# Final expert combine spread over three engines: read-back of the expert outputs in two-tile pieces on two DMA queues, gating on VectorE and ScalarE, last add on GpSimd

A Trainium2 kernel in raw Bass, reviewed for correctness before it was run.

## The reference

~~~python
import numpy as np
import jax
import jax.numpy as jnp
def _softmax(x, axis=-1):
    return jax.nn.softmax(x, axis=axis)
def _gelu(x):
    return jax.nn.gelu(x, approximate=True)
def _silu(x):
    return jax.nn.silu(x)
def _sigmoid(x):
    return jax.nn.sigmoid(x)
def _layernorm(x, axis=-1, eps=1e-05):
    m = jnp.mean(x, axis=axis, keepdims=True)
    v = jnp.var(x, axis=axis, keepdims=True)
    return (x - m) / jnp.sqrt(v + eps)
def _scatter_add(tgt, idx, src, axis=0):
    return tgt.at[idx].add(src)
def _segment_sum(src, seg, n):
    return jax.ops.segment_sum(src, seg, n)
kernel_name = 'mk_xattn_ffn_d1_seqx_r8_110481'
def setup_inputs(seed: int=0):
    np.random.seed(seed)
    _w = jnp.asarray
    def _rec_inputs():
        import jax
        import jax.numpy as jnp
        _rk = jax.random.key(seed)
        x = -0.0005207 + 1.001 * jax.random.normal(jax.random.fold_in(_rk, 1), (2, 512, 128), jnp.float32)
        _lenS = 512 - jax.random.randint(jax.random.fold_in(_rk, 7), (2,), 0, max(1, 512 // 4) + 1, jnp.int32)
        _lenS2 = 77 - jax.random.randint(jax.random.fold_in(_rk, 8), (2,), 0, max(1, 77 // 4) + 1, jnp.int32)
        _ctx_1024P = jax.random.normal(jax.random.fold_in(_rk, 11), (2, 16, 128), jnp.float32)
        _ctx_1024c = jax.random.dirichlet(jax.random.fold_in(_rk, 511), 0.3 * jnp.ones((16,), jnp.float32), (2, 77))
        _ctx_1024t = jnp.einsum('bsk,bkd->bsd', _ctx_1024c, _ctx_1024P)
        _ctx_1024t = _ctx_1024t * jax.lax.rsqrt(jnp.mean(jnp.square(_ctx_1024t)) + 1e-12) * 0.953939
        ctx_1024 = 4.13588e-05 + 0.999923 * (_ctx_1024t + 0.3 * jax.random.normal(jax.random.fold_in(_rk, 611), (2, 77, 128), jnp.float32))
        return (x, ctx_1024)
    x, ctx_1024 = _rec_inputs()
    def _L0_xattn_setup():
        import jax, jax.numpy as jnp
        import numpy as np
        DIM = 128
        DIM_CTX = 128
        DIM_HEAD = 64
        HEADS = 16
        INNER = DIM_HEAD * HEADS
        EPS = 1e-05
        def _split_heads(t):
            b, n, _ = t.shape
            return t.reshape(b, n, HEADS, DIM_HEAD).transpose(0, 2, 1, 3)
        key = jax.random.key(seed)
        ks = jax.random.split(key, 6)
        b, n, m = (2, 128, 512)
        x = jax.random.normal(ks[0], (b, n, DIM), dtype=jnp.float32)
        context = jax.random.normal(ks[1], (b, m, DIM_CTX), dtype=jnp.float32)
        W_q = jax.random.normal(ks[2], (DIM, INNER), dtype=jnp.float32) * DIM ** (-0.5)
        W_kv = jax.random.normal(ks[3], (DIM_CTX, 2 * INNER), dtype=jnp.float32) * DIM_CTX ** (-0.5)
        W_out = jax.random.normal(ks[4], (INNER, DIM), dtype=jnp.float32) * INNER ** (-0.5)
        ln_gamma = jnp.ones((DIM,), dtype=jnp.float32)
        ln_beta = jnp.zeros((DIM,), dtype=jnp.float32)
        return {'x': x, 'context': context, 'W_q': W_q, 'W_kv': W_kv, 'W_out': W_out, 'ln_gamma': ln_gamma, 'ln_beta': ln_beta}
    _L0_xattn_all = _L0_xattn_setup()
    _L0_xattn_in = {k: v for k, v in _L0_xattn_all.items() if k in ('W_q', 'W_kv', 'W_out', 'ln_gamma', 'ln_beta')}
    del _L0_xattn_all
    def _L0_ffn_setup():
        import jax, jax.numpy as jnp
        import numpy as np
        D_MODEL = 128
        D_FF = 512
        NUM_EXPERTS = 8
        TOP_K = 2
        key = jax.random.key(seed)
        ks = jax.random.split(key, 9)
        s = 0.02
        x = jax.random.normal(ks[0], (2, 256, D_MODEL), dtype=jnp.float32)
        Wg = jax.random.normal(ks[1], (D_MODEL, NUM_EXPERTS), dtype=jnp.float32) * s
        bg = jnp.zeros((NUM_EXPERTS,), dtype=jnp.float32)
        W1 = jax.random.normal(ks[2], (NUM_EXPERTS, D_MODEL, D_FF), dtype=jnp.float32) * s
        b1 = jnp.zeros((NUM_EXPERTS, D_FF), dtype=jnp.float32)
        W3 = jax.random.normal(ks[3], (NUM_EXPERTS, D_MODEL, D_FF), dtype=jnp.float32) * s
        b3 = jnp.zeros((NUM_EXPERTS, D_FF), dtype=jnp.float32)
        W2 = jax.random.normal(ks[4], (NUM_EXPERTS, D_FF, D_MODEL), dtype=jnp.float32) * s
        b2 = jnp.zeros((NUM_EXPERTS, D_MODEL), dtype=jnp.float32)
        return {'x': x, 'Wg': Wg, 'bg': bg, 'W1': W1, 'b1': b1, 'W3': W3, 'b3': b3, 'W2': W2, 'b2': b2}
    _L0_ffn_all = _L0_ffn_setup()
    _L0_ffn_in = {k: v for k, v in _L0_ffn_all.items() if k in ('Wg', 'bg', 'W1', 'b1', 'W3', 'b3', 'W2', 'b2')}
    del _L0_ffn_all
    return {'x': x, 'ctx_1024': ctx_1024, 'L0_xattn_W_q': _L0_xattn_in['W_q'], 'L0_xattn_W_kv': _L0_xattn_in['W_kv'], 'L0_xattn_W_out': _L0_xattn_in['W_out'], 'L0_xattn_ln_gamma': _L0_xattn_in['ln_gamma'], 'L0_xattn_ln_beta': _L0_xattn_in['ln_beta'], 'L0_ffn_Wg': _L0_ffn_in['Wg'], 'L0_ffn_bg': _L0_ffn_in['bg'], 'L0_ffn_W1': _L0_ffn_in['W1'], 'L0_ffn_b1': _L0_ffn_in['b1'], 'L0_ffn_W3': _L0_ffn_in['W3'], 'L0_ffn_b3': _L0_ffn_in['b3'], 'L0_ffn_W2': _L0_ffn_in['W2'], 'L0_ffn_b2': _L0_ffn_in['b2']}
def reference(x, ctx_1024, L0_xattn_W_q, L0_xattn_W_kv, L0_xattn_W_out, L0_xattn_ln_gamma, L0_xattn_ln_beta, L0_ffn_Wg, L0_ffn_bg, L0_ffn_W1, L0_ffn_b1, L0_ffn_W3, L0_ffn_b3, L0_ffn_W2, L0_ffn_b2):
    import jax
    import jax.numpy as jnp
    def _L0_xattn_ref(x, context, W_q, W_kv, W_out, ln_gamma, ln_beta):
        import jax, jax.numpy as jnp
        import numpy as np
        DIM = 128
        DIM_CTX = 128
        DIM_HEAD = 64
        HEADS = 16
        INNER = DIM_HEAD * HEADS
        EPS = 1e-05
        def _split_heads(t):
            b, n, _ = t.shape
            return t.reshape(b, n, HEADS, DIM_HEAD).transpose(0, 2, 1, 3)
        scale = DIM_HEAD ** (-0.5)
        mu = jnp.mean(x, axis=-1, keepdims=True)
        var = jnp.mean(jnp.square(x - mu), axis=-1, keepdims=True)
        xn = (x - mu) * jax.lax.rsqrt(var + EPS) * ln_gamma + ln_beta
        q = _split_heads(xn @ W_q) * scale
        kv = context @ W_kv
        k, v = jnp.split(kv, 2, axis=-1)
        k = _split_heads(k)
        v = _split_heads(v)
        sim = jnp.einsum('bhid,bhjd->bhij', q, k)
        attn = jax.nn.softmax(sim, axis=-1)
        out = jnp.einsum('bhij,bhjd->bhid', attn, v)
        b_, h_, n_, d_ = out.shape
        out = out.transpose(0, 2, 1, 3).reshape(b_, n_, h_ * d_)
        return out @ W_out
    def _L0_ffn_ref(x, Wg, bg, W1, b1, W3, b3, W2, b2):
        import jax, jax.numpy as jnp
        import numpy as np
        D_MODEL = 128
        D_FF = 512
        NUM_EXPERTS = 8
        TOP_K = 2
        logits = x @ Wg + bg
        probs = jax.nn.softmax(logits, axis=-1)
        top_v, top_i = jax.lax.top_k(probs, TOP_K)
        top_v = top_v / (top_v.sum(axis=-1, keepdims=True) + 1e-06)
        onehot = jax.nn.one_hot(top_i, NUM_EXPERTS, dtype=x.dtype)
        combine = jnp.einsum('bsk,bske->bse', top_v, onehot)
        out = jnp.zeros_like(x)
        for e in range(NUM_EXPERTS):
            h = jax.nn.silu(x @ W1[e] + b1[e]) * (x @ W3[e] + b3[e])
            out = out + combine[..., e:e + 1] * (h @ W2[e] + b2[e])
        return out
    x = x + _L0_xattn_ref(_layernorm(x, axis=-1), ctx_1024, L0_xattn_W_q, L0_xattn_W_kv, L0_xattn_W_out, L0_xattn_ln_gamma, L0_xattn_ln_beta)
    x = x + _L0_ffn_ref(_layernorm(x, axis=-1), L0_ffn_Wg, L0_ffn_bg, L0_ffn_W1, L0_ffn_b1, L0_ffn_W3, L0_ffn_b3, L0_ffn_W2, L0_ffn_b2)
    return x
_drawn_inputs = setup_inputs
def setup_inputs(seed=0):
    import zlib
    import numpy as np
    out = dict(_drawn_inputs(seed))
    spreads = {'L0_xattn_ln_gamma': (1.0, 0.2),
     'L0_xattn_ln_beta': (0.0, 0.285),
     'L0_ffn_bg': (0.0, 0.1),
     'L0_ffn_b1': (0.0, 0.8),
     'L0_ffn_b3': (0.0, 0.8),
     'L0_ffn_b2': (0.0, 0.517)}
    factors = {'L0_ffn_W1': 7.125, 'L0_ffn_W3': 7.068, 'L0_ffn_W2': 6.473}
    for name, (base, spread) in spreads.items():
        noise = np.random.default_rng([zlib.crc32(name.encode()), seed]).standard_normal(out[name].shape)
        drawn = base * np.exp(spread * noise) if base else spread * noise
        out[name] = jnp.asarray(drawn.astype(out[name].dtype))
    for name, factor in factors.items():
        out[name] = (out[name] * factor).astype(out[name].dtype)
    return out
~~~

## The kernel before

This version passed the check below.

Parts that the change does not touch are left out, as marked.

~~~python
from contextlib import ExitStack
import concourse.bass as bass
from concourse import mybir
F32 = mybir.dt.float32
F32R = mybir.dt.float32r
F16 = mybir.dt.float16
I32 = mybir.dt.int32
U32 = mybir.dt.uint32
ALU = mybir.AluOpType
ACT = mybir.ActivationFunctionType
AX = mybir.AxisListType
P = 128
BANK = 512
EPS = 1e-5
HALF_ROOT = -0.5
ROUND_128 = 1.5 * 2.0 ** 30
def build(nc, x, ctx_in, w_q, w_kv, w_out, gamma, beta, w_g, b_g, w_1, b_1, w_3, b_3, w_2, b_2, out):
    B, S, D = x.shape
    M = ctx_in.shape[1]
    INNER = w_q.shape[1]
    DH = 64
    H = INNER // DH
    PAIRS = H // 2
    E = w_1.shape[0]
    FF = w_1.shape[2]
    FC = FF // P
    T = B * S // P
    TB = S // P
    HM = H * M
    CH = -(-HM // P)
    N = B * S
    SCALE = DH ** -0.5
    assert D == P and TB * P == BANK and E == 8
    ctx = ExitStack()
    with ctx:
        def sb(name, shape, dt=F32):
            return ctx.enter_context(nc.sbuf_tensor(name, shape, dt))
        def sem(name):
            return ctx.enter_context(nc.semaphore(name))
        psum = ctx.enter_context(nc.psum_tensor("psum", [P, 8, BANK], F32))
        NT = (2 * N - E) // P + E
        K = 2
        PAD_ROW = N
        ROWS = 2 * N + P
# ... lines 45 to 65 left out
        VECS = 2
# ... lines 67 to 82 left out
        NP_ = 4
# ... lines 84 to 125 left out
        shifted = sb("shifted", [P, T, E])
        expo = sb("expo", [P, T, E])
        zsum = sb("zsum", [P, T])
        den = sb("den", [P, T])
        gate_w = sb("gate_w", [P, T, K])
        w13 = sb("w13", [P, E, 2, FF])
        w2 = sb("w2", [P, E, FC, P])
        y_back = sb("y_back", [P, K, T, P])
        xf_dram = nc.dram_tensor("xf_scratch", [ROWS, P], F32, kind="Internal")
        y_dram = nc.dram_tensor("y_scratch", [ROWS + NT * P, P], F32, kind="Internal")
        GR = 16
        YR = 6
# ... lines 138 to 144 left out
        xg = g_room[:, 0:GR * P].rearrange("p (n d) -> p n d", n=GR)
        y_sb = xnT[:, 0:YR, :]
        ld = {n: sem("ld_" + n) for n in ("x0", "x1", "ctx", "wq", "wk", "wv", "wout", "router", "vecs", "experts", "bias")}
        ident_ok = sem("ident_ok")
# ... lines 149 to 168 left out
        G = len(groups)
# ... lines 170 to 179 left out
        idx_ok = sem("idx_ok")
        eid_ok = sem("eid_ok")
        row_ok = sem("row_ok")
        r_dve = sem("r_dve")
        zero_ok = sem("zero_ok")
        ones_ok = sem("ones_ok")
        xf_st = sem("xf_st")
        xg_ok = [sem(f"xg_ok{n}") for n in range(GR)]
        y_st = [sem(f"y_st{n}") for n in range(YR)]
        xt_mm = sem("xt_mm")
        xt_ok = sem("xt_ok")
        up_mm = sem("up_mm")
        pre_ok = sem("pre_ok")
        silu_ok = sem("silu_ok")
        h_ok = sem("h_ok")
        ht_mm = sem("ht_mm")
        ht_ok = sem("ht_ok")
        y_mm = sem("y_mm")
        y_ok = sem("y_ok")
        shift_ok = sem("shift_ok")
        expo_ok = sem("expo_ok")
        back = [sem(f"back{n}") for n in range(B)]
        half_sum = sem("half_sum")
        o_ok = sem("o_ok")
        stored = sem("stored")
        PER = BANK // (B * M)
        kv_groups = [range(i, min(i + PER, PAIRS)) for i in range(0, PAIRS, PER)]
        h_groups = [(par, g) for g in kv_groups for par in range(2)]
        def head_cols(a, par, g):
            return a[:, :, (par * PAIRS + g.start) * M:(par * PAIRS + g.stop) * M]
        def bank_heads(bank, g):
            return bank[:, 0:len(g) * B * M].rearrange("p (b n) -> p b n", b=B)
        plan = [("ctxT", 0)] + [("kT", i) for i in range(len(kv_groups))] + [("wqT", i) for i in range(PAIRS // 4)]
        plan += [("vecs", 0)]
        plan += [("g", 0), ("g", 1), ("xnT", 0)] + [("g", i) for i in range(2, len(h_groups))] + [("xnT", 1)]
        xn_tiles = [range(0, 1), range(1, TB), range(TB, T)]
        emptied_by = {"ctxT": "a", "vecs": "a", "wqT": "a", "kT": "a", "g": "ad", "xnT": "a"}
        PB = 8
        def empties(n, who):
            return sum(who in emptied_by[k] for k, _ in plan[:n + 1])
        place = {key: n for n, key in enumerate(plan)}
        EARLY_VO = 2
        LEAD = 4
        LAG_T = 3
        halves = [range(0, TB), range(TB, T)]
        norms = [halves[0], halves[0], halves[1], halves[1], *groups]
        normed_by = [sum(len(g) for g in norms[:n + 1]) for n in range(len(norms))]
# ... lines 227 to 232 left out
            if t != T - 2:
                stage += [("y", t)]
        slot = {key: n for n, key in enumerate(stage)}
        OWN = {("voT", 4): 3, ("voT", 5): 4}
        bank_of, before, rotation = {}, {}, [7, 6]
        for key in stage:
            bank_of[key] = OWN[key] if key in OWN else rotation[0]
            if key not in OWN:
                rotation.reverse()
            before[key] = next((k for k in stage[:slot[key]][::-1] if bank_of[k] == bank_of[key]), None)
        XFT_BANK = [0, 2, 0, 2]
        LG_BANK = [1, 3, 1, 3]
        RANK_BANK, IDX_BANK = 4, 5
        def y_bank(t):
            return psum[:, IDX_BANK, 0:P] if t == T - 2 else stage_bank(("y", t))[:, 0:P]
        OUT_PARTS = [slice(0, 2), slice(2, 4), slice(4, 6), slice(6, 8)]
        assert T == 8
        def stage_bank(key):
            return psum[:, bank_of[key], :]
        def rows(c):
            return min(P, HM - c * P)
        block = ctx.enter_context(nc.Block())
        @block.sync
        def _(sp):
            x_v = x.rearrange("b (t p) d -> p (b t) d", p=P)
            sp.dma_start(x_sb[:, 0:TB, :], x_v[:, 0:TB, :]).then_inc(ld["x0"], 16)
            sp.dma_start(wkv_sb[:, 0:INNER], w_kv[:, 0:INNER]).then_inc(ld["wk"], 16)
            row = 0
            for src in (gamma.rearrange("(o p) -> o p", o=1), beta.rearrange("(o p) -> o p", o=1)):
                sp.dma_start(vec_rows[row:row + src.shape[0], :], src).then_inc(ld["vecs"], 16)
                row += src.shape[0]
            sp.dma_start(wkv_sb[:, INNER:2 * INNER], w_kv[:, INNER:2 * INNER]).then_inc(ld["wv"], 16)
            sp.dma_start(wout_sb, w_out.rearrange("(c p) d -> p c d", p=P)).then_inc(ld["wout"], 16)
            sp.dma_start(wg_sb[:, :], w_g[:, :]).then_inc(ld["router"], 16)
            sp.dma_start(bg_sb[:, :], b_g.partition_broadcast(P)).then_inc(ld["router"], 16)
            for e in range(E):
                sp.dma_start(w13[:, e, 0, :], w_1[e:e + 1, :, :].rearrange("a k n -> (a k) n")).then_inc(ld["experts"], 16)
                sp.dma_start(w13[:, e, 1, :], w_3[e:e + 1, :, :].rearrange("a k n -> (a k) n")).then_inc(ld["experts"], 16)
                sp.dma_start(w2[:, e, :, :], w_2[e:e + 1, :, :].rearrange("a (c k) n -> k (a c) n", k=P)).then_inc(ld["experts"], 16)
            sp.wait_ge(zero_ok, 1)
            sp.dma_start(xf_dram[PAD_ROW:PAD_ROW + P, :], zero_rows[:, :]).then_inc(xf_st, 16)
            sp.wait_ge(st_free, slot[("vo", len(vo_groups) - 1)] + 1)
            for a, src in enumerate((b_1, b_3)):
                sp.dma_start(early[:, a * E * FF:(a + 1) * E * FF],
                             src.rearrange("e f -> (e f)").partition_broadcast(P)).then_inc(ld["bias"], 16)
            sp.dma_start(early[:, 2 * E * FF:2 * E * FF + E * P],
                         b_2.rearrange("e d -> (e d)").partition_broadcast(P)).then_inc(ld["bias"], 16)
            for n, g in enumerate(groups):
                sp.wait_ge(ln_out, 2 * T + g.stop)
                for k in range(K):
                    row = k * (N + P) + g.start * P
                    sp.dma_start(xf_dram[row:row + len(g) * P, :].rearrange("(t p) d -> p t d", p=P),
                                 xf[:, g.start:g.stop, :]).then_inc(xf_st, 16)
            for s in range(YR):
                sp.wait_ge(y_st[s], 16 * len(range(s, NT, YR)))
            for b in range(B):
                for k in range(K):
                    row = k * (N + P) + b * BANK
                    sp.dma_start(y_back[:, k, b * TB:(b + 1) * TB, :],
                                 y_dram[row:row + BANK, :].rearrange("(t p) d -> p t d", p=P)).then_inc(back[b], 16)
            out_v = out.rearrange("b (t p) d -> p (b t) d", p=P)
            for n, tiles in enumerate(OUT_PARTS):
                sp.wait_ge(o_ok, tiles.stop)
                sp.dma_start(out_v[:, tiles, :], xn[:, tiles, :]).then_inc(stored, 16)
            sp.wait_ge(stored, 16 * len(OUT_PARTS))
        @block.gpsimd
        def _(pool):
            pool.memset(ident[:, :], 0.0).then_inc(ident_z, 1)
            pool.wait_ge(ident_z, 1)
            pool.affine_select(out=ident[:, :], in_=ident[:, :], compare_op=ALU.not_equal, fill=1.0,
                               base=0, pattern=[[-1, P]], channel_multiplier=1).then_inc(ident_ok, 1)
            pool.memset(neg_half[:, :], HALF_ROOT).then_inc(const_ok, 1)
            pool.memset(lower[:, :, :], 1.0).then_inc(const_ok, 1)
            pool.memset(before_me[:, :], 1.0).then_inc(const_ok, 1)
            pool.memset(count_init[:, :], 0.0).then_inc(const_ok, 1)
            pool.memset(zero_rows[:, :], 0.0).then_inc(zero_ok, 1)
            def other_constants():
                pool.wait_ge(const_ok, 4)
                pool.affine_select(out=lower[:, :, :], in_=lower[:, :, :], compare_op=ALU.is_gt, fill=0.0,
                                   base=0, pattern=[[1, E], [-1, E]], channel_multiplier=0).then_inc(const_ok, 1)
                pool.affine_select(out=before_me[:, :], in_=before_me[:, :], compare_op=ALU.is_gt, fill=0.0,
# ... lines 314 to 328 left out
            def rstd_step(n):
                tiles = slice(norms[n].start, norms[n].stop)
                pool.wait_ge(ln_mv, normed_by[n])
                pool.tensor_scalar(rstd[:, tiles], mv[:, tiles, 1], EPS, None, ALU.add).then_inc(ln_pool, 1)
                pool.wait_ge(ln_pool, 2 * n + 1)
                pool.tensor_tensor(rstd[:, tiles], rstd[:, tiles], neg_half[:, tiles], ALU.pow).then_inc(ln_pool, 1)
# ... lines 335 to 338 left out
            def add_x(t):
                pool.wait_ge(st_free, slot[("y", t)] + 1)
                pool.tensor_tensor(x2[:, t, :], x_sb[:, t, :], xf[:, t, :], ALU.add).then_inc(x2_ok, 1)
            for t in range(T):
                if t >= LAG_T:
                    add_x(t - LAG_T)
                if t - LAG_T == TB - 1:
                    rstd_step(4)
                pool.wait_ge(s_rcp, t + 1)
                pool.tensor_tensor(prob[:, t % NP_, :].rearrange("p (h m) -> p h m", h=H),
                                   prob[:, t % NP_, :].rearrange("p (h m) -> p h m", h=H),
                                   rowsum[:, t, :].rearrange("p (h o) -> p h o", o=1).broadcast_to([P, H, M]),
                                   ALU.mult).then_inc(s_norm, 1)
                if t == 0:
                    second = slice(TB, T)
                    pool.wait_ge(st_free, slot[("xnT", 2)] + 1)
                    pool.tensor_scalar(xn_hi[:, second, :], xnT[:, second, :], 1.0, 1.0, ALU.mult, ALU.mult).then_inc(xn_split, 1)
                    pool.wait_ge(xn_split, 1)
                    pool.tensor_tensor(xn_lo[:, second, :], xnT[:, second, :], xn_hi[:, second, :].bitcast(F32),
# ... lines 358 to 361 left out
            def gather(j):
                if j == 0:
                    pool.wait_ge(idx_ok, 1)
                    pool.wait_ge(xf_st, 16 * (1 + K * G))
                elif j >= GR:
                    pool.wait_ge(xt_mm, j - GR + 1)
                pool.indirect_dma_start(xg[:, j % GR, :], None, xf_dram[:, :],
                                        bass.IndirectOffsetOnAxis(ap=idx[:, j:j + 1], axis=0)).then_inc(xg_ok[j % GR], 16)
            def scatter(j):
                pool.wait_ge(y_ok, j + 1)
                if j == 0:
                    pool.wait_ge(row_ok, 1)
                pool.indirect_dma_start(y_dram[:, :], bass.IndirectOffsetOnAxis(ap=out_row[:, j:j + 1], axis=0),
                                        y_sb[:, j % YR, :], None).then_inc(y_st[j % YR], 16)
            AHEAD = 8
            for j in range(AHEAD):
                gather(j)
            for j in range(NT):
                if j + AHEAD < NT:
                    gather(j + AHEAD)
                scatter(j)
        @block.scalar
        def _(act):
            act.dma_start(ctx_sb[:, :, :], ctx_in.rearrange("b m d -> m b d")).then_inc(ld["ctx"], 16)
            act.dma_start(x_sb[:, TB:T, :], x.rearrange("b (t p) d -> p (b t) d", p=P)[:, TB:T, :]).then_inc(ld["x1"], 16)
            act.dma_start(wq_sb, w_q[:, :]).then_inc(ld["wq"], 16)
            def empty_xnT(n, bank):
                tiles = slice(xn_tiles[n].start, xn_tiles[n].stop)
                for dst in (xn_hi, xnT) if n < 2 else (xnT,):
                    ins = act.activation(dst[:, tiles, :], bank[:, 0:len(xn_tiles[n]) * P].rearrange("p (a d) -> p a d", d=P),
                                         ACT.Identity, scale=gamma_sb, bias=beta_sb)
                return ins
            for n, (kind, i) in enumerate(plan):
                bank = psum[:, n % PB, :]
                act.wait_ge(pre_mm, n + 1)
                if kind == "ctxT":
                    ins = act.activation(ctxT[:, :], bank[:, 0:B * M], ACT.Copy)
                elif kind == "vecs":
                    ins = act.activation(vecs[:, :], bank[:, 0:VECS], ACT.Copy)
                elif kind == "wqT":
                    ins = act.activation(wqT[:, 4 * i:4 * i + 4, :], bank.rearrange("p (a d) -> p a d", d=P), ACT.Copy)
                elif kind == "kT":
                    g = kv_groups[i]
                    ins = act.activation(kT[:, g.start:g.stop, :],
                                         bank[:, 0:len(g) * B * M].rearrange("p (a m) -> p a m", a=len(g)), ACT.Copy)
                elif kind == "xnT":
                    if i == 0:
                        act.wait_ge(pre_act, place[("vecs", 0)] + 1)
                    ins = empty_xnT(i, bank)
                else:
                    par, g = h_groups[i]
                    ins = act.activation(head_cols(g_hi, par, g), bank_heads(bank, g), ACT.Copy, scale=SCALE)
                ins.then_inc(pre_act, 1)
            def empty_stage(key, dst, src):
                act.wait_ge(st_mm, slot[key] + 1)
                act.activation(dst, src, ACT.Copy).then_inc(st_free, 1)
            def empty_xfT(n):
                g = groups[n]
                act.wait_ge(xft_mm, n + 1)
                act.activation(xfT[:, 0:len(g) * P], psum[:, XFT_BANK[n], 0:len(g) * P], ACT.Copy).then_inc(xft_ok, 1)
            def exps(t):
                act.wait_ge(s_sub, t + 1)
# ... lines 424 to 428 left out
            for i, (par, g) in enumerate(h_groups):
                act.wait_ge(st_mm, slot[("voT", i)] + 1)
                act.activation(head_cols(voT, par, g), bank_heads(stage_bank(("voT", i)), g), ACT.Copy).then_inc(st_free, 1)
                if i == 1:
                    exps(1)
            def empty_chunks(key, g, dst):
                full = [c for c in g if rows(c) == P]
                src = stage_bank(key).rearrange("p (a d) -> p a d", d=P)
                ins = act.activation(dst[:, full[0]:full[-1] + 1, :], src[:, 0:len(full), :], ACT.Copy)
                if len(full) < len(g):
                    c = g[-1]
                    ins = act.activation(dst[0:rows(c), c, :], src[0:rows(c), len(full), :], ACT.Copy)
                ins.then_inc(st_free, 1)
            act.wait_ge(st_mm, slot[("xnT", 2)] + 1)
# ... lines 443 to 462 left out
            act.wait_ge(shift_ok, 1)
            act.activation(expo[:, :, :], shifted[:, :, :], ACT.Exp).then_inc(expo_ok, 1)
            act.preload_act_table(ACT.Silu)
            def expert_xT(j):
                act.wait_ge(xt_mm, j + 1)
                if j >= 2:
                    act.wait_ge(up_mm, j - 1)
                act.activation(xt[:, j % 2, :], psum[:, 6, 0:P], ACT.Copy).then_inc(xt_ok, 1)
            expert_xT(0)
            for j in range(NT + 1):
                if j + 1 < NT:
                    expert_xT(j + 1)
                if j < NT:
                    act.wait_ge(pre_ok, j + 1)
                    if j >= 2:
                        act.wait_ge(h_ok, j - 1)
                    act.activation(silu[:, j % 2, :], pre[:, j % 3, 0, :], ACT.Silu).then_inc(silu_ok, 1)
                if j >= 1:
                    act.wait_ge(ht_mm, j)
                    if j >= 3:
                        act.wait_ge(y_mm, j - 2)
                    act.activation(hT[:, (j - 1) % 2, :, :], psum[:, 4 + (j - 1) % 2, :].rearrange("p (c d) -> p c d", c=FC),
                                   ACT.Copy).then_inc(ht_ok, 1)
        @block.vector
        def _(dve):
            def copy_bank(n, kind, i):
                bank = psum[:, n % PB, :]
                dve.wait_ge(pre_mm, n + 1)
                par, g = h_groups[i]
                dve.wait_ge(pre_act, empties(n, "a"))
                dve.scalar_tensor_tensor(
                    out=head_cols(g_lo, par, g), in0=bank_heads(bank, g), scalar=SCALE,
                    in1=head_cols(g_hi, par, g).bitcast(F32), op0=ALU.mult, op1=ALU.subtract).then_inc(pre_dve, 1)
            stat = [0]
            def ln_stats(src, tiles):
                for t in tiles:
                    dve.bn_stats(stats[:, t, :], src[:, t, :]).then_inc(ln_stat, 1)
                    stat[0] += 1
                for k, t in enumerate(tiles):
                    dve.wait_ge(ln_stat, stat[0] - len(tiles) + k + 1)
                    dve.bn_aggr(mv[:, t, :], stats[:, t, :]).then_inc(ln_mv, 1)
            def ln_apply(n, src, dst):
                dve.wait_ge(ln_pool, 2 * n + 2)
                for t in norms[n]:
                    dve.tensor_scalar(dst[:, t, :], src[:, t, :], mv[:, t, 0:1], rstd[:, t:t + 1],
                                      ALU.subtract, ALU.mult).then_inc(ln_out, 1)
            dve.wait_ge(ld["x0"], 16)
            ln_stats(x_sb, halves[0])
            ln_apply(0, x_sb, xn)
            dve.wait_ge(ln_out, TB)
            ln_stats(xn, halves[0])
            dve.wait_ge(ld["x1"], 16)
            ln_stats(x_sb, halves[1])
            ln_apply(1, xn, xn)
            ln_apply(2, x_sb, xn)
            for n, (kind, i) in enumerate(plan):
                if kind == "g":
                    copy_bank(n, kind, i)
                elif kind == "xnT":
                    if i == 1:
                        dve.wait_ge(ln_out, 3 * TB)
                        ln_stats(xn, halves[1])
                    tiles = slice(xn_tiles[i].start, xn_tiles[i].stop)
                    dve.wait_ge(pre_act, empties(n, "a"))
# ... lines 527 to 533 left out
            def sums(t):
                dve.wait_ge(s_exp, t + 1)
                dve.tensor_reduce(rowsum[:, t, :], heads(t), AX.X, ALU.add).then_inc(s_dve, 1)
                chain[0] += 1
                dve.wait_ge(s_dve, chain[0])
                dve.reciprocal(rowsum[:, t, :], rowsum[:, t, :]).then_inc(s_rcp, 1)
            for t in range(T):
# ... lines 541 to 546 left out
                dve.tensor_tensor(heads(t), scores(t),
                                  negmax[:, t, :].rearrange("p (h o) -> p h o", o=1).broadcast_to([P, H, M]),
                                  ALU.add).then_inc(s_sub, 1)
                if t == 0:
                    ln_apply(3, xn, xn)
                for k in {T - 3: [0], T - 2: [1], T - 1: [2, 3]}.get(t, []):
                    dve.wait_ge(x2_ok, k + 1)
                    ln_stats(x2, [k])
                if t >= 1:
                    sums(t - 1)
            ln_apply(4, x2, xf)
            sums(T - 1)
            dve.wait_ge(const_ok, 14)
            dve.wait_ge(ld["router"], 32)
            route = [0]
            def link(ins):
                ins.then_inc(r_dve, 1)
                route[0] += 1
                dve.wait_ge(r_dve, route[0])
            def late_stats(t):
                dve.wait_ge(x2_ok, t + 1)
                ln_stats(x2, [t])
            def add_direct(t):
                dve.wait_ge(*((y6_mm, 1) if t == T - 2 else (st_mm, slot[("y", t)] + 1)))
                dve.tensor_tensor(x2[:, t, :], x_sb[:, t, :], y_bank(t), ALU.add).then_inc(x2_ok, 1)
                late_stats(t)
            def top_two(n):
                g = groups[n]
                dve.wait_ge(lg_mm, n + 1)
                link(dve.tensor_tensor(lg[:, g.start:g.stop, :],
                                       psum[:, LG_BANK[n], 0:len(g) * E].rearrange("p (t e) -> p t e", e=E),
                                       bg_sb[:, :].rearrange("p (o e) -> p o e", o=1).broadcast_to([P, len(g), E]), ALU.add))
# ... lines 579 to 590 left out
                dve.tensor_tensor(sel[:, g.start:g.stop, :], mask[:, g.start:g.stop, 0, :], mask[:, g.start:g.stop, 1, :],
                                  ALU.add).then_inc(sel_ok, 1)
            def ranks(n):
                g = groups[n]
                dve.wait_ge(rk_mm, n + 1)
                for t in g:
                    ins = dve.tensor_tensor(ranked[:, t, :, :], mask[:, t, :, :],
                                            psum[:, RANK_BANK, t * E:(t + 1) * E].rearrange("p (o e) -> p o e", o=1)
                                            .broadcast_to([P, K, E]), ALU.mult)
                ins.then_inc(rk_read, 1)
                dve.wait_ge(rk_read, n + 1)
                with nc.allow_low_precision(reason="counts are whole numbers below 2048"):
                    link(dve.tensor_reduce(rank_i[:, g.start:g.stop, :], ranked[:, g.start:g.stop, :, :], AX.X, ALU.add))
                link(dve.tensor_scalar(floor_i[:, g.start:g.stop, :], rank_i[:, g.start:g.stop, :], -P, None, ALU.bitwise_and))
            def one_hots(n):
                g = groups[n]
                link(dve.tensor_tensor(q_of[:, g.start:g.stop, :], rank_i[:, g.start:g.stop, :], floor_i[:, g.start:g.stop, :],
                                       ALU.subtract))
                link(dve.tensor_tensor(val[:, g.start:g.stop, :], row_of[:, g.start:g.stop, :], q_of[:, g.start:g.stop, :],
                                       ALU.subtract))
                for t in g:
                    for k in range(K):
                        dve.tensor_scalar(perm[:, t, k, :], iota_q[:, :], q_of[:, t, k:k + 1], val[:, t, k:k + 1],
                                          ALU.is_equal, ALU.mult).then_inc(perm_ok, 1)
            late_stats(4)
            top_two(0)
            late_stats(5)
            add_direct(6)
            ln_apply(5, x2, xf)
            ranks(0)
            ln_apply(6, x2, xf)
            one_hots(0)
            add_direct(7)
            top_two(1)
            ranks(1)
            ln_apply(7, x2, xf)
            one_hots(1)
            top_two(2)
# ... lines 629 to 631 left out
            totals = psum[:, RANK_BANK, T * E:(T + 1) * E]
            link(dve.tensor_scalar(padded[:, :], totals, ROUND_128, ROUND_128, ALU.add, ALU.subtract))
            link(dve.tensor_tensor(low_pad[:, :, :], lower[:, :, :],
                                   padded[:, :].rearrange("p (o e) -> p o e", o=1).broadcast_to([P, E, E]), ALU.mult))
            link(dve.tensor_reduce(base[:, :], low_pad[:, :, :], AX.X, ALU.add))
            link(dve.tensor_tensor(based[:, :, :, :].rearrange("p t k e -> p (t k) e"),
                                   mask[:, :, :, :].rearrange("p t k e -> p (t k) e"),
                                   base[:, :].rearrange("p (o e) -> p o e", o=1).broadcast_to([P, T * K, E]), ALU.mult))
            link(dve.tensor_reduce(start_of[:, :, :], based[:, :, :, :], AX.X, ALU.add))
            link(dve.tensor_tensor(start_of[:, :, :], start_of[:, :, :], floor_i[:, :, :], ALU.add))
            dve.tensor_tensor(tile_hit[:, :, :, :].rearrange("p t k j -> p (t k) j"),
                              iota_j[:, :].rearrange("p (o j) -> p o j", o=1).broadcast_to([P, T * K, NT]),
                              start_of[:, :, :].rearrange("p t (k o) -> p (t k) o", o=1).broadcast_to([P, T * K, NT]),
                              ALU.is_equal).then_inc(hit_ok, 1)
            dve.tensor_tensor(shifted[:, :, :], top_v[:, :, :], top_v[:, :, 0:1].broadcast_to([P, T, E]),
                              ALU.subtract).then_inc(shift_ok, 1)
            one_hots(2)
            one_hots(3)
            link(dve.tensor_tensor(end_e[:, :], base[0:1, :], padded[0:1, :], ALU.add))
            link(dve.tensor_tensor(ended[:, :, :], iota_j[0:1, :].rearrange("p (j o) -> p j o", o=1).broadcast_to([1, NT, E]),
                                   end_e[:, :].rearrange("p (o e) -> p o e", o=1).broadcast_to([1, NT, E]), ALU.is_ge))
            link(dve.tensor_reduce(eid_f[:, :], ended[:, :, :], AX.X, ALU.add))
            dve.tensor_scalar(eid[:, :], eid_f[:, :], float(E - 1), None, ALU.min).then_inc(eid_ok, 1)
            dve.wait_ge(idx_mm, 1)
            dve.tensor_scalar(idx[:, :], psum[:, IDX_BANK, 0:NT], row_base[:, 0:1], None, ALU.add).then_inc(idx_ok, 1)
            link(dve.scalar_tensor_tensor(out=unused[:, :], in0=psum[:, IDX_BANK, 0:NT], scalar=0.0, in1=iota_pad[:, :],
                                          op0=ALU.is_equal, op1=ALU.mult))
            dve.scalar_tensor_tensor(out=out_row[:, :], in0=psum[:, IDX_BANK, 0:NT], scalar=row_base[:, 0:1], in1=unused[:, :],
                                     op0=ALU.add, op1=ALU.add).then_inc(row_ok, 1)
            dve.wait_ge(eid_ok, 1)
            dve.wait_ge(ld["bias"], 48)
            expert = {}
            def bias_up(j):
                expert[j] = dve.value_load(eid[0:1, j:j + 1], min_val=0, max_val=E - 1)
                dve.wait_ge(up_mm, j + 1)
                if j >= 3:
                    dve.wait_ge(h_ok, j - 2)
                    dve.wait_ge(silu_ok, j - 2)
                dve.tensor_tensor(pre[:, j % 3, :, :], psum[:, 2 * (j % 2):2 * (j % 2) + 2, :],
                                  b13[:, :, bass.ds(expert[j], 1), :].rearrange("p a e f -> p a (e f)"),
                                  ALU.add).then_inc(pre_ok, 1)
            def bias_down(j):
                dve.wait_ge(y_mm, j + 1)
                if j >= YR:
                    dve.wait_ge(y_st[j % YR], 16 * (j // YR))
                dve.tensor_tensor(y_sb[:, j % YR, :], psum[:, 7, 0:P],
                                  b2[:, bass.ds(expert[j], 1), :].rearrange("p e d -> p (e d)"), ALU.add).then_inc(y_ok, 1)
            def gates():
                dve.wait_ge(expo_ok, 1)
                link(dve.tensor_reduce(zsum[:, :], expo[:, :, :], AX.X, ALU.add))
                link(dve.tensor_tensor(den[:, :], expo[:, :, 0], expo[:, :, 1], ALU.add))
                link(dve.scalar_tensor_tensor(out=den[:, :], in0=zsum[:, :], scalar=1e-6, in1=den[:, :], op0=ALU.mult, op1=ALU.add))
                link(dve.reciprocal(den[:, :], den[:, :]))
                link(dve.tensor_tensor(gate_w[:, :, :], expo[:, :, 0:K],
                                       den[:, :].rearrange("p (t o) -> p t o", o=1).broadcast_to([P, T, K]), ALU.mult))
            for j in range(NT + 2):
                if j < NT:
                    bias_up(j)
                if j >= 2:
                    bias_down(j - 2)
                if j < NT:
                    dve.wait_ge(silu_ok, j + 1)
                    dve.wait_ge(pre_ok, j + 1)
                    if j >= 2:
                        dve.wait_ge(ht_mm, j - 1)
                    dve.tensor_tensor(h[:, j % 2, :], silu[:, j % 2, :], pre[:, j % 3, 1, :], ALU.mult).then_inc(h_ok, 1)
                if j == 4:
                    gates()
            for t in range(T):
                if t % TB == 0:
                    dve.wait_ge(back[t // TB], 16 * K)
                dve.scalar_tensor_tensor(out=x2[:, t, :], in0=y_back[:, 0, t, :], scalar=gate_w[:, t, 0:1], in1=x2[:, t, :],
                                         op0=ALU.mult, op1=ALU.add).then_inc(half_sum, 1)
                dve.wait_ge(half_sum, t + 1)
                dve.scalar_tensor_tensor(out=xn[:, t, :], in0=y_back[:, 1, t, :], scalar=gate_w[:, t, 1:2], in1=x2[:, t, :],
                                         op0=ALU.mult, op1=ALU.add).then_inc(o_ok, 1)
        @block.tensor
        def _(pe):
            def mm3(dst, w_h, w_l, m_h, m_l):
                pe.matmul(dst, w_h, m_h, start=True, stop=False)
                pe.matmul(dst, w_l, m_h, start=False, stop=False)
                return pe.matmul(dst, w_h, m_l, start=False, stop=True)
            def open_pre(n):
                if n >= PB:
                    for who, s in (("a", pre_act), ("d", pre_dve)):
                        if who in emptied_by[plan[n - PB][0]]:
                            pe.wait_ge(s, empties(n - PB, who))
                return psum[:, n % PB, :]
            def both_parities(banks, g, done, left, right):
                for k, pair in enumerate(g):
                    for par in range(2):
                        r = slice(DH * par, DH * par + DH)
                        ins = pe.matmul(bank_heads(banks[par], g)[:, :, k * M:(k + 1) * M], left[r, pair, :],
                                        right[r, pair, :].rearrange("p (b m) -> p b m", b=B),
                                        start=True, stop=True)
                        if k == len(g) - 1:
                            ins.then_inc(done, 1)
            def tokens_T(n, bank):
                pe.wait_ge(ln_out, 2 * TB * (n // 2 + 1))
                for k, t in enumerate(xn_tiles[n]):
                    ins = pe.transpose(bank[:, k * P:(k + 1) * P], xn[:, t, :], ident[:, :])
                return ins
            pe.wait_ge(ident_ok, 1)
# ... lines 735 to 772 left out
            def score_mm(t):
                b = t // TB
                for n, tiles in enumerate(xn_tiles):
                    if t == tiles.start:
# ... lines 777 to 779 left out
                for k in range(3):
                    cols = slice(k * BANK, min((k + 1) * BANK, HM))
                    ins = mm3(psum[:, 3 * (t % 2) + k, 0:cols.stop - cols.start], xn_hi[:, t, :], xn_lo[:, t, :],
                              g_hi[:, b, cols], g_lo[:, b, cols])
# ... lines 784 to 951 left out
_INS = ['x', 'ctx_1024', 'L0_xattn_W_q', 'L0_xattn_W_kv', 'L0_xattn_W_out', 'L0_xattn_ln_gamma', 'L0_xattn_ln_beta',
        'L0_ffn_Wg', 'L0_ffn_bg', 'L0_ffn_W1', 'L0_ffn_b1', 'L0_ffn_W3', 'L0_ffn_b3', 'L0_ffn_W2', 'L0_ffn_b2']
_OUTS = [((2, 512, 128), 'float32')]
def kernel(**inputs):
# ... lines 956 to 961 left out
    for name in _INS:
        a = _np.ascontiguousarray(inputs[name])
        arrays[f"in_{name}_dram"] = a
        args.append(nc.dram_tensor(f"in_{name}_dram", a.shape, _mybir.dt.from_np(a.dtype), kind="ExternalInput").ap())
    for i, (shape, dtype) in enumerate(_OUTS):
        dt = _mybir.dt.from_np(_np.dtype(dtype))
        args.append(nc.dram_tensor(f"out_{i}_dram", shape, dt, kind="ExternalOutput").ap())
# ... lines 969 to 973 left out
~~~

## The change

The tail of the kernel reads each token's two expert outputs back from DRAM, weights them by the router gates and adds the residual. This version cuts the read-back into two-tile pieces, each with its own semaphore. The first choice is issued from the sync queue and the second from the scalar queue. VectorE folds the first choice into `x2`, ScalarE scales the second choice in place, and GpSimd adds the two into `xn`, so the steps pipeline tile by tile. The stores to `out` follow as before.

~~~diff
--- before.py
+++ after.py
@@ -197,10 +197,12 @@
         y_mm = sem("y_mm")
         y_ok = sem("y_ok")
         shift_ok = sem("shift_ok")
         expo_ok = sem("expo_ok")
-        back = [sem(f"back{n}") for n in range(B)]
+        back = [[sem(f"back{n}_{k}") for k in range(K)] for n in range(T // 2)]
+        second_ok = sem("second_ok")
         half_sum = sem("half_sum")
+        gate_ok = sem("gate_ok")
         o_ok = sem("o_ok")
         stored = sem("stored")
         PER = BANK // (B * M)
         kv_groups = [range(i, min(i + PER, PAIRS)) for i in range(0, PAIRS, PER)]
@@ -250,8 +252,12 @@
         def stage_bank(key):
             return psum[:, bank_of[key], :]
         def rows(c):
             return min(P, HM - c * P)
+        def read_back(queue, n, k):
+            row = k * (N + P) + 2 * n * P
+            queue.dma_start(y_back[:, k, 2 * n:2 * n + 2, :],
+                            y_dram[row:row + 2 * P, :].rearrange("(t p) d -> p t d", p=P)).then_inc(back[n][k], 16)
         block = ctx.enter_context(nc.Block())
         @block.sync
         def _(sp):
             x_v = x.rearrange("b (t p) d -> p (b t) d", p=P)
@@ -284,13 +290,10 @@
                     sp.dma_start(xf_dram[row:row + len(g) * P, :].rearrange("(t p) d -> p t d", p=P),
                                  xf[:, g.start:g.stop, :]).then_inc(xf_st, 16)
             for s in range(YR):
                 sp.wait_ge(y_st[s], 16 * len(range(s, NT, YR)))
-            for b in range(B):
-                for k in range(K):
-                    row = k * (N + P) + b * BANK
-                    sp.dma_start(y_back[:, k, b * TB:(b + 1) * TB, :],
-                                 y_dram[row:row + BANK, :].rearrange("(t p) d -> p t d", p=P)).then_inc(back[b], 16)
+            for n in range(T // 2):
+                read_back(sp, n, 0)
             out_v = out.rearrange("b (t p) d -> p (b t) d", p=P)
             for n, tiles in enumerate(OUT_PARTS):
                 sp.wait_ge(o_ok, tiles.stop)
                 sp.dma_start(out_v[:, tiles, :], xn[:, tiles, :]).then_inc(stored, 16)
@@ -379,8 +382,12 @@
             for j in range(NT):
                 if j + AHEAD < NT:
                     gather(j + AHEAD)
                 scatter(j)
+            for t in range(T):
+                pool.wait_ge(half_sum, t + 1)
+                pool.wait_ge(second_ok, t + 1)
+                pool.tensor_tensor(xn[:, t, :], x2[:, t, :], y_back[:, 1, t, :], ALU.add).then_inc(o_ok, 1)
         @block.scalar
         def _(act):
             act.dma_start(ctx_sb[:, :, :], ctx_in.rearrange("b m d -> m b d")).then_inc(ld["ctx"], 16)
             act.dma_start(x_sb[:, TB:T, :], x.rearrange("b (t p) d -> p (b t) d", p=P)[:, TB:T, :]).then_inc(ld["x1"], 16)
@@ -482,8 +489,17 @@
                     if j >= 3:
                         act.wait_ge(y_mm, j - 2)
                     act.activation(hT[:, (j - 1) % 2, :, :], psum[:, 4 + (j - 1) % 2, :].rearrange("p (c d) -> p c d", c=FC),
                                    ACT.Copy).then_inc(ht_ok, 1)
+            for slot_ring in range(YR):
+                act.wait_ge(y_st[slot_ring], 16 * len(range(slot_ring, NT, YR)))
+            for n in range(T // 2):
+                read_back(act, n, 1)
+            act.wait_ge(gate_ok, 1)
+            for t in range(T):
+                if t % 2 == 0:
+                    act.wait_ge(back[t // 2][1], 16)
+                act.activation(y_back[:, 1, t, :], y_back[:, 1, t, :], ACT.Copy, scale=gate_w[:, t, 1:2]).then_inc(second_ok, 1)
         @block.vector
         def _(dve):
             def copy_bank(n, kind, i):
                 bank = psum[:, n % PB, :]
@@ -681,10 +697,11 @@
                 link(dve.tensor_reduce(zsum[:, :], expo[:, :, :], AX.X, ALU.add))
                 link(dve.tensor_tensor(den[:, :], expo[:, :, 0], expo[:, :, 1], ALU.add))
                 link(dve.scalar_tensor_tensor(out=den[:, :], in0=zsum[:, :], scalar=1e-6, in1=den[:, :], op0=ALU.mult, op1=ALU.add))
                 link(dve.reciprocal(den[:, :], den[:, :]))
-                link(dve.tensor_tensor(gate_w[:, :, :], expo[:, :, 0:K],
-                                       den[:, :].rearrange("p (t o) -> p t o", o=1).broadcast_to([P, T, K]), ALU.mult))
+                dve.tensor_tensor(gate_w[:, :, :], expo[:, :, 0:K],
+                                  den[:, :].rearrange("p (t o) -> p t o", o=1).broadcast_to([P, T, K]), ALU.mult).then_inc(gate_ok, 1)
+                dve.wait_ge(gate_ok, 1)
             for j in range(NT + 2):
                 if j < NT:
                     bias_up(j)
                 if j >= 2:
@@ -697,15 +714,12 @@
                     dve.tensor_tensor(h[:, j % 2, :], silu[:, j % 2, :], pre[:, j % 3, 1, :], ALU.mult).then_inc(h_ok, 1)
                 if j == 4:
                     gates()
             for t in range(T):
-                if t % TB == 0:
-                    dve.wait_ge(back[t // TB], 16 * K)
+                if t % 2 == 0:
+                    dve.wait_ge(back[t // 2][0], 16)
                 dve.scalar_tensor_tensor(out=x2[:, t, :], in0=y_back[:, 0, t, :], scalar=gate_w[:, t, 0:1], in1=x2[:, t, :],
                                          op0=ALU.mult, op1=ALU.add).then_inc(half_sum, 1)
-                dve.wait_ge(half_sum, t + 1)
-                dve.scalar_tensor_tensor(out=xn[:, t, :], in0=y_back[:, 1, t, :], scalar=gate_w[:, t, 1:2], in1=x2[:, t, :],
-                                         op0=ALU.mult, op1=ALU.add).then_inc(o_ok, 1)
         @block.tensor
         def _(pe):
             def mm3(dst, w_h, w_l, m_h, m_l):
                 pe.matmul(dst, w_h, m_h, start=True, stop=False)
~~~

## The check

The check is the build for the chip, then a run in the instruction-level simulator with its race detector on. The run must end, and the outputs must be finite and agree with the reference within bounds. The ways it can end:

A. it passes
B. a data race: two accesses to the same memory (SBUF, PSUM or DRAM) that nothing orders, a PSUM bank conflict among them
C. a semaphore race: a wait that different increments can meet, or an increment or clear that is not ordered with a wait and can change what the wait sees
D. deadlock or hang: instructions wait on each other for ever, whether the build finds the cycle, the simulator stops, or the run times out
E. NaN or inf turns up in an output or on the way
F. wrong values: finite, but they differ from the reference by more than the check allows
G. a read of memory that was never written or still holds another tile's data, or an access out of bounds
H. the build refuses the kernel: no space, an operand or instruction that the hardware rules do not allow, or a check of the builder such as low-precision accumulation
I. the chip stops the program with an error

## The review, before the run

**1. `xn` has a new writer.** Pool now writes `xn[:, t, :]`, where VectorE wrote it before. Earlier users of `xn` are VectorE's LayerNorm passes and PE's transposes. Pool first passes `pool.wait_ge(half_sum, t + 1)`. VectorE raises `half_sum` only after `dve.wait_ge(back[t // 2][0], 16)`, and that DMA is issued only after sync has drained every `y_st`. The whole expert phase is therefore behind Pool's write, as it was behind VectorE's. Stores wait on `o_ok` at 2, 4, 6 and 8; Pool raises it once per tile, in order, eight times. Safe.

**2. `x2` across engines.** VectorE updates `x2[:, t, :]` in place and increments `half_sum`; Pool reads it after `half_sum >= t + 1`. Nothing writes that tile afterwards. The removed `dve.wait_ge(half_sum, t + 1)` protected a VectorE read that no longer exists. Safe.

**3. `y_back[:, 1]` in place.** The scalar-queue DMA writes it, ScalarE scales it, Pool reads it. ScalarE waits `back[t // 2][1] >= 16` at even `t`, and one piece covers tiles 2n and 2n+1, so odd `t` is covered. Pool waits `second_ok >= t + 1`. The sync DMAs write only `y_back[:, 0]`. Input and output of the activation are the same access pattern, so there is no shifted overlap. Safe.

**4. `gate_w`.** VectorE writes it once in `gates()` at `j == 4`, with `NT + 2 = 25` trips. `gate_ok` goes to 1; ScalarE waits for it before its scale operand, and VectorE waits for it in place of `link`. The `route` counter falls by one with its increment, so later `r_dve` counts stay consistent.

**5. DRAM read-back.** `row = k * (N + P) + 2 * n * P` gives rows 0–1023 for k=0 and 1152–2175 for k=1. These are the same rows as before, in 256-row pieces, and below `ROWS = 2176`. ScalarE repeats sync's drain of `y_st`. With NT = 23 and YR = 6 the counts are 4,4,4,4,4,3, summing to 23 scatters. Each wait is for the final value, so no partial mix of completions can meet it.

**6. Semaphores.** Each of the eight `back[n][k]` receives one DMA of 16 and is waited at 16. None of these eight is shared by two DMAs in flight, which is the hazard the Trainium skill's "DMA: Bandwidth & Descriptors" warns of. `second_ok`, `half_sum` and `o_ok` each have one in-order producing engine. The net addition is eight semaphores. The visible declarations, with a generous guess for the omitted ones, come to roughly a hundred, against the 256 on the core, of which some are reserved.

**7. Deadlock.** ScalarE reaches its `y_st` waits after its last `hT` copy, so PE, VectorE `bias_down` and Pool's scatters can all finish. Pool reaches its final loop after issuing the last scatter, so it holds up no `y_st`. Sync issues its reads before waiting on `o_ok`. VectorE's tail waits only on sync's DMAs. ScalarE's tail waits on its own DMAs and on the earlier `gate_ok`. There is no cycle.

**8. Operands and numerics.** Pool touches only SBUF. All tail tensors are fp32. The product is rounded before the add. The slice `gate_w[:, t, 1:2]` is `[P, 1]`. `slot_ring` does not shadow `slot`, which `empty_stage` uses.

**Least trusted place:** `ACT.Copy, scale=gate_w[:, t, 1:2]`. Visible `Copy` calls use a numeric scale, and the visible per-partition scale uses `ACT.Identity`. The skill's "ScalarE: Activation LUTs" allows scale as an immediate or a `[128,1]` pointer. It also says cheap functions such as copy are in every table set, so the active Silu set serves. No bias pointer is passed. A builder refusal is possible but unlikely.

Chances: A 88%, B 4%, C 1%, D 1%, E 0.5%, F 1.5%, G 0.5%, H 3%, I 0.5%.

Forecast: A.

## The result

The version passed the check. It also gave the right result on a Trainium2 chip.

## Which parts matter

Each of these was run through the same check:

- the change without its part at lines 486 to 486 (from `@block.vector`) of the kernel before: deadlocked ("DeadlockException: Deadlock detected! / simulate(): machine quiescent with 6 timeline(s) still parked — deadlock: /   core 0 I-113: parked on SemWait { wait: SyncWait { sync_type: semaphore, id: 196, ant_name: Some("o_ok"), wait_mode: sem_ge_imm, wait_value: Some(2), wait_reg: None }, receive_overhead_ns: 0 }")

## Why

The new tail is a chain across four instruction streams, and it holds because every link has one producer and an exact count.

**A run shows that ScalarE's tail is needed.** In code order, Pool's final loop runs `pool.wait_ge(half_sum, t + 1)`, then `pool.wait_ge(second_ok, t + 1)`, then the add that raises `o_ok`. Only ScalarE's tail raises `second_ok`. Sync issues its four read-backs and then runs `sp.wait_ge(o_ok, tiles.stop)`, with a first stop of 2.

With the ScalarE tail left out, nothing raises `second_ok`. Pool stops at its first tile, before any `o_ok` increment, and the wait for `o_ok` at 2 never ends. The reported deadlock names exactly that wait and value. The message counts six parked timelines but prints one, so Pool's position comes from the code. With the tail in place, ScalarE raises `second_ok` eight times, VectorE raises `half_sum` eight times, and Pool's eight adds meet the stops 2, 4, 6 and 8.

**Scatter to read-back through DRAM.** Pool scatters into `y_dram`, and two other queues read it. Both issuers first drain every ring semaphore to its final value. With NT = 23 and YR = 6 the rings take 4, 4, 4, 4, 4 and 3 scatters. ScalarE's own loop, `act.wait_ge(y_st[slot_ring], ...)`, matters because sync's drain orders nothing on the scalar queue. Dropping it would let the second-choice reads run ahead of the scatters (not run).

**Pieces and semaphores.** `read_back` covers two tiles, and each `back[n][k]` gets one DMA of 16 and is awaited at 16. Waiting only at even `t` is enough, because one piece holds tiles 2n and 2n+1. Keeping one semaphore per batch for several pieces, with a wait for each piece, would let engine completions of one piece fill the count awaited for another (not run). Rows run from 0 to 1023 and from 1152 to 2175, as before, inside `ROWS = 2176`.

**In-place scaling of `y_back[:, 1]`.** The DMA writes it, ScalarE rewrites it after `back[t // 2][1]`, and Pool reads it after `second_ok`. If Pool waited on the DMA semaphore instead, it could read the unscaled values (not run). In the tail VectorE and sync use only index 0, so the two halves do not meet before Pool's add.

**`x2` and `xn`.** VectorE's in-place update of `x2[:, t, :]` raises `half_sum`, and Pool reads after it. The removed `dve.wait_ge(half_sum, t + 1)` guarded a VectorE read that has moved to Pool, where the same wait now stands. Pool's write to `xn` follows the whole expert phase, because `half_sum` lies behind the `back` DMAs and those lie behind `y_st`.

**`gate_w`.** Once ScalarE reads the gates, a semaphore that only VectorE awaits is no longer an obvious guard. `gate_ok` gives a named one. It also looks implied already: VectorE waits for it at `j == 4`, before `bias_down(3)`, and ScalarE's drain needs all 23 scatters. That redundancy was not run.

**Numerics and operands.** The product is rounded to fp32 before the add. The full version met the bounds and gave the right result on the chip, so `ACT.Copy` with a `[P, 1]` scale builds and computes the product.

The evidence does not test the other waits one by one. It also does not show whether the tail is faster.

## On a chip

The simulator pass alone leaves open whether the scatters have really landed in DRAM when the two other queues read them. The Trainium skill's "DMA: Bandwidth & Descriptors" says queues give no such order and only the full completion count does, and the code waits for the full count on both queues. The reported chip run gave the right result, which agrees but does not cover every timing.

## The review in hindsight

The forecast was right. The deciding steps were the link-by-link count of the tail (points 1 to 3) and the cycle check in point 7, "Pool reaches its final loop after issuing the last scatter, so it holds up no `y_st`". The run without ScalarE's tail bears out the dependence those points describe: with `second_ok` unraised, `o_ok` never reaches 2.

The place marked as least trusted, `ACT.Copy` with a per-partition scale, was checked against the documented operand forms and left as a small risk. The pass and the chip result close it. The semaphore total of "roughly a hundred" was partly a guess over unseen lines; the build shows that the total fits. Point 4 could have added that the `y_st` drain already orders `gate_w` for ScalarE. No real flaw was found.

## What to carry to other kernels

When a step moves from one engine to several, write down for each buffer the engine that now writes it, the engine that now reads it, and the semaphore between them, then count increments against each wait. A producer missing in such a chain can show up as a parked wait on another engine, as it did here at the end of the chain, so trace back from the printed semaphore to the first link nobody raises. When a DMA is cut into pieces that are awaited one by one, give each piece in flight its own semaphore, and make every issuing queue wait for the earlier writes, itself or behind an engine that has.
